# Double-buffered hidden activations and a reworked separate-wait helper in a fused attention plus expert-layer kernel

A Trainium2 kernel in raw Bass, reviewed for correctness before it was run.

## The reference

~~~python
import numpy as np
import jax
import jax.numpy as jnp
def _softmax(x, axis=-1):
    return jax.nn.softmax(x, axis=axis)
def _gelu(x):
    return jax.nn.gelu(x, approximate=True)
def _silu(x):
    return jax.nn.silu(x)
def _sigmoid(x):
    return jax.nn.sigmoid(x)
def _layernorm(x, axis=-1, eps=1e-05):
    m = jnp.mean(x, axis=axis, keepdims=True)
    v = jnp.var(x, axis=axis, keepdims=True)
    return (x - m) / jnp.sqrt(v + eps)
def _scatter_add(tgt, idx, src, axis=0):
    return tgt.at[idx].add(src)
def _segment_sum(src, seg, n):
    return jax.ops.segment_sum(src, seg, n)
kernel_name = 'mk_prb_d1_jaxref_r4_de97dd'
def setup_inputs(seed: int=0):
    np.random.seed(seed)
    _w = jnp.asarray
    def _L0_attn_setup():
        import jax, jax.numpy as jnp
        import numpy as np
        D_IN = 256
        D_OUT = 256
        key = jax.random.key(seed)
        kx, kq, kk, kv = jax.random.split(key, 4)
        B, S = (4, 512)
        scale = 1.0 / np.sqrt(D_IN)
        return {'x': jax.random.normal(kx, (B, S, D_IN), dtype=jnp.float32), 'Wq': jax.random.normal(kq, (D_IN, D_OUT), dtype=jnp.float32) * scale, 'Wk': jax.random.normal(kk, (D_IN, D_OUT), dtype=jnp.float32) * scale, 'Wv': jax.random.normal(kv, (D_IN, D_OUT), dtype=jnp.float32) * scale}
    _L0_attn_in = _L0_attn_setup()
    def _L0_ffn_setup():
        import jax, jax.numpy as jnp
        import numpy as np
        DMODEL = 256
        N_EXPERTS = 16
        EXPERT_SIZE = 64
        K = 4
        key = jax.random.key(seed)
        k1, k2, k3, k4 = jax.random.split(key, 4)
        std_sel = 1.0 / np.sqrt(DMODEL)
        std_val = 1.0 / np.sqrt(N_EXPERTS * EXPERT_SIZE)
        return {'x': jax.random.normal(k1, (4, 512, DMODEL), dtype=jnp.float32), 'expert_sel': jax.random.normal(k2, (N_EXPERTS, DMODEL), dtype=jnp.float32) * std_sel, 'keys': jax.random.normal(k3, (N_EXPERTS, DMODEL, EXPERT_SIZE), dtype=jnp.float32) * std_sel, 'values': jax.random.normal(k4, (N_EXPERTS, EXPERT_SIZE, DMODEL), dtype=jnp.float32) * std_val, 'route_scale': jnp.ones((1,), dtype=jnp.float32)}
    _L0_ffn_in = _L0_ffn_setup()
    _d = {'L0_attn_x': _L0_attn_in['x'], 'L0_attn_Wq': _L0_attn_in['Wq'], 'L0_attn_Wk': _L0_attn_in['Wk'], 'L0_attn_Wv': _L0_attn_in['Wv'], 'L0_ffn_expert_sel': _L0_ffn_in['expert_sel'], 'L0_ffn_keys': _L0_ffn_in['keys'], 'L0_ffn_values': _L0_ffn_in['values'], 'L0_ffn_route_scale': _L0_ffn_in['route_scale']}
    _x0 = _d['L0_attn_x']
    _d['L0_attn_x'] = jax.random.normal(jax.random.fold_in(jax.random.key(seed), 1), (16, 1024, 256), dtype=_x0.dtype)
    del _x0
    return _d
def reference(L0_attn_x, L0_attn_Wq, L0_attn_Wk, L0_attn_Wv, L0_ffn_expert_sel, L0_ffn_keys, L0_ffn_values, L0_ffn_route_scale):
    def _L0_attn_ref(x, Wq, Wk, Wv):
        import jax, jax.numpy as jnp
        import numpy as np
        D_IN = 256
        D_OUT = 256
        q = jnp.einsum('bsd,de->bse', x, Wq)
        k = jnp.einsum('bsd,de->bse', x, Wk)
        v = jnp.einsum('bsd,de->bse', x, Wv)
        S = x.shape[1]
        d_k = k.shape[-1]
        scores = jnp.einsum('bqe,bke->bqk', q, k) / jnp.sqrt(jnp.float32(d_k))
        causal = jnp.tril(jnp.ones((S, S), dtype=bool))
        scores = jnp.where(causal, scores, -jnp.inf)
        weights = jax.nn.softmax(scores, axis=-1)
        return jnp.einsum('bqk,bke->bqe', weights, v)
    def _L0_ffn_ref(x, expert_sel, keys, values, route_scale):
        import jax, jax.numpy as jnp
        import numpy as np
        DMODEL = 256
        N_EXPERTS = 16
        EXPERT_SIZE = 64
        K = 4
        sel_logits = jnp.einsum('btd,ed->bte', x, expert_sel)
        sel_probs = jax.nn.sigmoid(sel_logits)
        _, sel_index = jax.lax.top_k(sel_probs, K)
        sel_val = jnp.take_along_axis(sel_probs, sel_index, axis=-1)
        sel_val = sel_val / jnp.clip(sel_val.sum(-1, keepdims=True), 1e-09)
        sel_val = sel_val * route_scale
        scores_all = jax.nn.relu(jnp.einsum('btd,edh->bteh', x, keys))
        values_all = jnp.einsum('bteh,ehv->btev', scores_all, values)
        sel_idx_exp = sel_index[..., None]
        selected = jnp.take_along_axis(values_all, sel_idx_exp, axis=2)
        out = (selected * sel_val[..., None]).sum(axis=2)
        return out
    x = L0_attn_x
    xn = _layernorm(x, axis=-1)
    x = x + _L0_attn_ref(xn, L0_attn_Wq, L0_attn_Wk, L0_attn_Wv) + _L0_ffn_ref(xn, L0_ffn_expert_sel, L0_ffn_keys, L0_ffn_values, L0_ffn_route_scale)
    return x
_drawn_inputs = setup_inputs
def setup_inputs(seed=0):
    import zlib
    import numpy as np
    out = dict(_drawn_inputs(seed))
    spreads = {}
    factors = {}
    for name, (base, spread) in spreads.items():
        noise = np.random.default_rng([zlib.crc32(name.encode()), seed]).standard_normal(out[name].shape)
        drawn = base * np.exp(spread * noise) if base else spread * noise
        out[name] = jnp.asarray(drawn.astype(out[name].dtype))
    for name, factor in factors.items():
        out[name] = (out[name] * factor).astype(out[name].dtype)
    return out
~~~

## The kernel before

This version failed with a data race:

~~~text
RaceCondition: Single-core race (core 0)
WRITE(hid) without proper synchronization with prior op READ(hid) which is DVE instruction #192, but this WRITE is only synchronized with DVE instructions through #191.
Prior Instruction I-1643 : DVE TensorTensor wait:S[h_high]>=R[DVE_tmp_1637] out=[dt.float32r@h_lo_set:[[1024, 128], [1, 512]]] in=[dt.float32@hid_set:[[512, 128], [1, 512]], dt.float32@h_hi_set:[[1024, 128], [1, 512]]] op=AluOpType.subtract  update:S[h_low]++1
Current Instruction I-1669 : DVE TensorScalarPtr wait:S[up_full]>=R[DVE_tmp_1666] out=[dt.float32@hid_set:[[512, 128], [1, 512]]] in=[dt.float32@ps_u1_set:[[512, 128], [1, 512]], 0, dt.float32@gates_set+6656:[[8192, 128], [1, 512]]] op0=AluOpType.max reverse0=False op1=AluOpType.mult reverse1=False apply_transpose=False is_tensor_scalar_addr=False is_scalar_tensor_tensor=True is_tensor_tensor_scan=False negate_second_output=False  update:S[h_ready]++1
~~~

~~~python
from contextlib import ExitStack
import concourse.bass as bass
from concourse import mybir
P = 128
F32 = mybir.dt.float32
F32R = mybir.dt.float32r
ALU = mybir.AluOpType
ACT = mybir.ActivationFunctionType
AX = mybir.AxisListType
NB, S, D = 16, 1024, 256
NE, ES, TOPK = 16, 64, 4
HID = NE * ES
DC = D // P
NT = S // P
HC = HID // P
BLK = 256
NBLK = S // BLK
UPB = HC // 2
NU = NBLK * UPB
VW = D + NE
EPS = 1e-5
BIG = 3.0e38
def ring_jobs(prep, rest):
    jobs = []
    for i in range(NT):
        if prep:
            jobs += [("T", j) for j in T_AT.get(i, [])]
        jobs += [("PT", i, j) for j in range(i // 4 + 1)]
    return jobs + [s for s in rest if s[0] in "VQG"]
T_AT = {6: [0, 1], 7: [2, 3]}
STATS_AT = {2: [0, 1], 3: [2, 3], 4: [4, 5], 5: [6, 7]}
TAIL = ([("V", t) for t in range(4)] + [("U", 9)] + [("V", t) for t in range(4, 8)]
        + [("U", 10), ("U", 11), ("Q", 0), ("U", 12), ("G",), ("Q", 1), ("U", 13), ("U", 14),
           ("U", 15), ("Q", 2), ("Q", 3)])
TAIL_LAST = [("U", u) for u in range(9, NU)]
START_JOBS = ([("T", j) for j in range(4)] + [("V", t) for t in range(NT)]
              + [("Q", j) for j in range(4)] + [("G",)])
JOBS = ring_jobs(True, TAIL)
JOBS_LAST = ring_jobs(False, TAIL_LAST)
N0, N1 = len(START_JOBS), len(JOBS)
UPDATES = [("attn", 0), ("attn", 1), ("attn", 2), ("moe", 0), ("attn", 3), ("attn", 4), ("attn", 5),
           ("attn", 6), ("moe", 1), ("attn", 7), ("moe", 2), ("moe", 3)]
NUPD = len(UPDATES)
class Period:
    def __init__(self, turn, half, last=False):
        self.turn, self.half, self.last = turn, half, last
        self.par = half
        self.jobs = JOBS_LAST if last else JOBS
        self.tail = TAIL_LAST if last else TAIL
    def at(self, each, more):
        return self.turn * (2 * each) + (each * self.half + more)
    def row(self, ahead=0):
        return self.at(1, ahead)
    def bank(self, job):
        return (N0 + N1 * self.half + self.jobs.index(job)) % 2
    def filled(self, job):
        return self.at(N1, N0 + self.jobs.index(job) + 1)
    def rounded(self, job):
        return self.at(N1 - 1, N0 - 1 + self.index_no_gate(job) + 1)
    def index_no_gate(self, job):
        return [j for j in self.jobs if j[0] != "G"].index(job)
    def reusable(self, job):
        return self.at(N1, N0 + self.jobs.index(job) - 1)
    def update(self, u):
        return self.at(NUPD, 1 + UPDATES.index(u) + 1)
class Start(Period):
    def __init__(self):
        self.turn, self.half, self.last, self.par = 0, -1, False, 1
        self.jobs, self.tail = START_JOBS, []
    def at(self, each, more):
        return each * self.half + more
    def bank(self, job):
        return self.jobs.index(job) % 2
    def filled(self, job):
        return self.jobs.index(job) + 1
    def rounded(self, job):
        return self.index_no_gate(job) + 1
    def reusable(self, job):
        return self.jobs.index(job) - 1
def wait_apart(engine, sem, value, set_long_ago):
    if not isinstance(value, int):
        value = engine.snap(value)
    engine.wait_ge(set_long_ago, 1)
    engine.wait_ge(sem, value)
def key_split(i):
    ext = (i + 1) * P
    return (ext, 1) if ext <= 512 else (ext // 2, 2)
def build(nc, x, wqt, wkt, wvs, keys, values, route, ident_in, mask_in, out):
    ctx = ExitStack()
    with ctx:
        def sb(name, shape, dt=F32):
            return ctx.enter_context(nc.sbuf_tensor(name, shape, dt))
        def psum(name, shape):
            return ctx.enter_context(nc.psum_tensor(name, shape, F32))
        def sem(name):
            return ctx.enter_context(nc.semaphore(name))
        a_hi, a_lo = (sb(f"a_{s}", [P, DC, D], F32R) for s in ("hi", "lo"))
        wv_hi, wv_lo = (sb(f"wv_{s}", [P, DC, VW], F32R) for s in ("hi", "lo"))
        up_hi, up_lo = (sb(f"up_{s}", [P, DC, HID], F32R) for s in ("hi", "lo"))
        dn_hi, dn_lo = (sb(f"dn_{s}", [P, HC, D], F32R) for s in ("hi", "lo"))
        xbuf = sb("xbuf", [P, 2, NT, D])
        xn = sb("xn", [P, NT, D])
        xt_hi, xt_lo = (sb(f"xt_{s}", [P, 2, DC, S], F32R) for s in ("hi", "lo"))
        q_hi, q_lo = (sb(f"q_{s}", [P, DC, S], F32R) for s in ("hi", "lo"))
        v_hi, v_lo = (sb(f"v_{s}", [P, NT, D], F32R) for s in ("hi", "lo"))
        prob = sb("prob", [P, S])
        pt_hi, pt_lo = (sb(f"pt_{s}", [P, NT, P], F32R) for s in ("hi", "lo"))
        hid = sb("hid", [P, 2, BLK])
        h_hi, h_lo = (sb(f"h_{s}", [P, 2, 2, BLK], F32R) for s in ("hi", "lo"))
        gates = sb("gates", [P, NBLK, HC, BLK])
        ident = sb("ident", [P, P])
        mask = sb("mask", [P, P])
        stats = sb("stats", [P, NT, 6])
        meanvar = sb("meanvar", [P, NT, 2])
        vareps = sb("vareps", [P, NT])
        minus_half = sb("minus_half", [P, NT])
        rstd = sb("rstd", [P, NT])
        neg_max = sb("neg_max", [P, NT])
        row_sum = sb("row_sum", [P, NT])
        row_inv = sb("row_inv", [P, NT])
        e_logit = sb("e_logit", [P, NT, NE])
        e_plus = sb("e_plus", [P, NT, NE])
        sel_prob = sb("sel_prob", [P, NT, NE + 4])
        top8 = sb("top8", [P, NT, 8])
        others = sb("others", [P, NT, NE + 4])
        chosen = sb("chosen", [P, NT, NE])
        gate_sum = sb("gate_sum", [P, NT])
        gate_max = sb("gate_max", [P, NT])
        gate_inv = sb("gate_inv", [P, NT])
        gate_scale = sb("gate_scale", [P, NT])
        gate_tok = sb("gate_tok", [P, NT, NE])
        gate_t = sb("gate_t", [P, P])
        route_sb = sb("route_sb", [P, 1])
        raw = gates[:].rearrange("p a b c -> p (a b c)")
        cut = [0]
        def stage(n):
            cut[0] += n
            return raw[:, cut[0] - n:cut[0]]
        wqt_raw = stage(DC * D).rearrange("p (c n) -> p c n", c=DC)
        wkt_raw = stage(DC * D).rearrange("p (c n) -> p c n", c=DC)
        a_raw = stage(DC * D)
        wvs_raw = stage(DC * VW)
        up_raw = stage(DC * HID)
        dn_raw = stage(HC * D)
        ps_s = psum("ps_s", [P, 2, 512])
        ps_ring = [psum(f"ps_ring{i}", [P, 512]) for i in range(2)]
        ps_pv = psum("ps_pv", [P, 512])
        ps_acc = psum("ps_acc", [P, 2, D])
        ps_u = [psum(f"ps_u{i}", [P, 2, BLK]) for i in range(2)]
        gate_dram = nc.dram_tensor("gate_scratch", (NE, S), F32, kind="Internal").ap()
        x_in = sem("x_in")
        wq_in = sem("wq_in")
        wv_in = sem("wv_in")
        up_in = sem("up_in")
        dn_in = sem("dn_in")
        const_in = sem("const_in")
        consts_set = sem("consts_set")
        a_full = sem("a_full")
        a_scaled = sem("a_scaled")
        w_hi = sem("w_hi")
        w_lo = sem("w_lo")
        stats_done = sem("stats_done")
        aggr_done = sem("aggr_done")
        var_ready = sem("var_ready")
        rstd_ready = sem("rstd_ready")
        xn_ready = sem("xn_ready")
        ring_full = sem("ring_full")
        ring_hi = sem("ring_hi")
        ring_free = sem("ring_free")
        scores_full = sem("scores_full")
        diag_masked = sem("diag_masked")
        max_ready = sem("max_ready")
        exp_done = sem("exp_done")
        inv_ready = sem("inv_ready")
        pv_full = sem("pv_full")
        up_full = sem("up_full")
        h_ready = sem("h_ready")
        h_high = sem("h_high")
        h_low = sem("h_low")
        acc_full = sem("acc_full")
        x_updates = sem("x_updates")
        choice = sem("choice")
        gates_ready = sem("gates_ready")
        scratch_in = sem("scratch_in")
        gates_in = [sem(f"gates_in{k}") for k in range(NBLK)]
        stored = sem("stored")
        N_CHOICE = 10
        rows = x.rearrange("b (t p) d -> b p t d", p=P)
        out_rows = out.rearrange("b (t p) d -> b p t d", p=P)
        def one_row(view, n):
            return view[bass.ds(n, 1)].rearrange("b p t d -> p (b t) d")
        block = ctx.enter_context(nc.Block())
        def periods(engine, body):
            with engine.Fori(0, NB // 2 - 1) as turn:
                body(Period(turn, 0))
                body(Period(turn, 1))
            body(Period(NB // 2 - 1, 0))
            body(Period(NB // 2 - 1, 1, last=True))
        @block.sync
        def _(sp):
            sp.sem_inc(stored, 1)
            sp.dma_start(xbuf[:, 0], one_row(rows, 0)).then_inc(x_in, 16)
            sp.dma_start(wqt_raw, wqt.rearrange("(c p) n -> p c n", p=P)).then_inc(wq_in, 16)
            sp.dma_start(wkt_raw, wkt.rearrange("(c p) n -> p c n", p=P)).then_inc(wq_in, 16)
            sp.dma_start(ident[:], ident_in).then_inc(const_in, 16)
            sp.dma_start(mask[:], mask_in).then_inc(const_in, 16)
            sp.dma_start(route_sb[:], route.to_broadcast([P, 1])).then_inc(const_in, 16)
            sp.dma_start(wvs_raw.rearrange("p (c n) -> p c n", c=DC),
                         wvs.rearrange("(c p) n -> p c n", p=P)).then_inc(wv_in, 16)
            sp.dma_start(up_raw.rearrange("p (c n) -> p c n", c=DC),
                         keys.rearrange("(c p) n -> p c n", p=P)).then_inc(up_in, 16)
            sp.dma_start(dn_raw.rearrange("p (c n) -> p c n", c=HC),
                         values.rearrange("(c p) n -> p c n", p=P)).then_inc(dn_in, 16)
            def spread_gates(q, k):
                for half in range(2):
                    src = gate_dram.rearrange("(c h) s -> h c s", h=2)[half:half + 1, :,
                                                                       k * BLK:(k + 1) * BLK]
                    sp.dma_start(gates[half * ES:(half + 1) * ES, k],
                                 src.to_broadcast([ES, HC, BLK])).then_inc(gates_in[k], 16)
            def write_gates(q):
                sp.wait_ge(ring_free, q.filled(("G",)))
                for t in range(NT):
                    sp.dma_start(gate_dram[:, t * P:(t + 1) * P],
                                 gate_t[t * NE:(t + 1) * NE, :]).then_inc(scratch_in, 16)
            start = Start()
            write_gates(start)
            sp.wait_ge(w_lo, 4)
            sp.wait_ge(scratch_in, 16 * NT)
            for k in range(NBLK):
                spread_gates(start, k)
            def period(q):
                if not q.last:
                    sp.wait_ge(stored, q.at(16 * NBLK, 1))
                    sp.dma_start(xbuf[:, 1 - q.par], one_row(rows, q.row(1))).then_inc(x_in, 16)
                def store(k):
                    sp.wait_ge(x_updates, q.update(("moe", k)))
                    sp.dma_start(one_row(out_rows, q.row())[:, 2 * k:2 * k + 2],
                                 xbuf[:, q.par, 2 * k:2 * k + 2]).then_inc(stored, 16)
                for k in range(3):
                    store(k)
                if not q.last:
                    for k in range(NBLK):
                        wait_apart(sp, gates_in[k], q.at(32, 32), scratch_in)
                    write_gates(q)
                    sp.wait_ge(scratch_in, q.at(16 * NT, 32 * NT))
                    for k in range(NBLK):
                        sp.wait_ge(h_ready, q.at(NU, 2 + UPB * (k + 1)))
                        spread_gates(q, k)
                store(3)
            periods(sp, period)
            sp.wait_ge(stored, 16 * NBLK * NB + 1)
        @block.gpsimd
        def _(pool):
            def normalise(q):
                n = q.at(1, 2)
                pool.wait_ge(var_ready, n)
                nc.gpsimd.tensor_tensor(rstd[:], vareps[:], minus_half[:], ALU.pow).then_inc(rstd_ready, 1)
                wait_apart(pool, rstd_ready, n, consts_set)
                for t in range(NT):
                    nc.gpsimd.tensor_scalar(xn[:, t], xbuf[:, 1 - q.par, t], meanvar[:, t, 0:1],
                                            rstd[:, t:t + 1], ALU.subtract, ALU.mult).then_inc(xn_ready, 1)
            normalise(Start())
            periods(pool, lambda q: None if q.last else normalise(q))
        @block.scalar
        def _(act):
            act.sem_inc(exp_done, 1)
            def copy(to, of):
                return nc.scalar.activation(to, of, ACT.Copy)
            act.wait_ge(a_full, 1)
            nc.scalar.activation(a_raw, ps_u[0][:].rearrange("p a b -> p (a b)"), ACT.Copy,
                                 scale=D ** -0.5).then_inc(a_scaled, 1)
            act.wait_ge(a_scaled, 1)
            copy(a_hi[:].rearrange("p a b -> p (a b)"), a_raw).then_inc(w_hi, 1)
            act.wait_ge(wv_in, 16)
            copy(wv_hi[:].rearrange("p a b -> p (a b)"), wvs_raw).then_inc(w_hi, 1)
            def round_job(q, job):
                kind, bank = job[0], ps_ring[q.bank(job)]
                to = 1 - q.par
                act.wait_ge(ring_full, q.filled(job))
                if kind == "T":
                    j = job[1]
                    ins = copy(xt_hi[:, to, :, j * BLK:(j + 1) * BLK],
                               bank[:].rearrange("p (c s) -> p c s", c=DC))
                elif kind == "PT":
                    i, j = job[1:]
                    n = min(4, i + 1 - 4 * j)
                    ins = copy(pt_hi[:, 4 * j:4 * j + n].rearrange("p a b -> p (a b)"), bank[:, 0:n * P])
                elif kind == "V":
                    t = job[1]
                    copy(v_hi[:, t], bank[:, 0:D])
                    ins = nc.scalar.activation(e_logit[:, t], bank[:, D:VW], ACT.Exp, scale=-1.0)
                else:
                    o, s = job[1] % 2, job[1] // 2
                    ins = copy(q_hi[:, o, s * 512:(s + 1) * 512], bank[:])
                ins.then_inc(ring_hi, 1)
            def round_unit(q, u):
                act.wait_ge(h_ready, q.at(NU, 2 + u + 1))
                copy(h_hi[:, u % 2], hid[:]).then_inc(h_high, 1)
            start = Start()
            for job in START_JOBS[:4]:
                round_job(start, job)
            act.wait_ge(up_in, 16)
            copy(up_hi[:].rearrange("p a b -> p (a b)"), up_raw).then_inc(w_hi, 1)
            act.wait_ge(dn_in, 16)
            copy(dn_hi[:].rearrange("p a b -> p (a b)"), dn_raw).then_inc(w_hi, 1)
            for job in START_JOBS[4:]:
                if job[0] != "G":
                    round_job(start, job)
            def period(q):
                for i in range(NT):
                    n, banks = key_split(i)
                    act.wait_ge(max_ready, q.at(NT, i + 1))
                    nc.scalar.activation(prob[:, 0:n * banks].rearrange("p (a b) -> p a b", a=banks),
                                         ps_s[:, 0:banks, 0:n], ACT.Exp, bias=neg_max[:, i:i + 1],
                                         accum_out=row_sum[:, i:i + 1]).then_inc(exp_done, 1)
                    round_unit(q, i)
                    if not q.last:
                        for j in T_AT.get(i, []):
                            round_job(q, ("T", j))
                    for j in range(i // 4 + 1):
                        round_job(q, ("PT", i, j))
                round_unit(q, 8)
                for s in q.tail:
                    if s[0] == "U":
                        round_unit(q, s[1])
                    elif s[0] != "G":
                        round_job(q, s)
            periods(act, period)
        @block.vector
        def _(dve):
            dve.sem_inc(h_ready, 2)
            dve.sem_inc(x_updates, 1)
            nc.vector.memset(minus_half[:], -0.5)
            nc.vector.memset(sel_prob[:, :, NE:NE + 4], -1.0).then_inc(consts_set, 1)
            def statistics(q, tiles):
                dve.wait_ge(x_in, q.at(16, 32))
                for t in tiles:
                    nc.vector.bn_stats(stats[:, t], xbuf[:, 1 - q.par, t]).then_inc(stats_done, 1)
                for t in tiles:
                    wait_apart(dve, stats_done, q.at(NT, NT + t + 1), consts_set)
                    nc.vector.bn_aggr(meanvar[:, t], stats[:, t]).then_inc(aggr_done, 1)
                if NT - 1 in tiles:
                    dve.wait_ge(aggr_done, q.at(NT, 2 * NT))
                    nc.vector.tensor_scalar(vareps[:], meanvar[:, :, 1], EPS, None,
                                            ALU.add).then_inc(var_ready, 1)
            def take_low(q, job):
                kind, bank = job[0], ps_ring[q.bank(job)]
                to = 1 - q.par
                if kind == "G":
                    dve.wait_ge(ring_full, q.filled(job))
                    if not isinstance(q, Start):
                        dve.wait_ge(scratch_in, q.at(16 * NT, 16 * NT))
                    nc.vector.tensor_copy(gate_t[:], bank[:, 0:P]).then_inc(ring_free, 1)
                    return
                dve.wait_ge(ring_hi, q.rounded(job))
                if kind == "T":
                    j = job[1]
                    at = (slice(None), to, slice(None), slice(j * BLK, (j + 1) * BLK))
                    lo, src, hi = xt_lo[at], bank[:].rearrange("p (c s) -> p c s", c=DC), xt_hi[at]
                elif kind == "PT":
                    i, j = job[1:]
                    n = min(4, i + 1 - 4 * j)
                    lo = pt_lo[:, 4 * j:4 * j + n].rearrange("p a b -> p (a b)")
                    hi = pt_hi[:, 4 * j:4 * j + n].rearrange("p a b -> p (a b)")
                    src = bank[:, 0:n * P]
                elif kind == "V":
                    t = job[1]
                    lo, src, hi = v_lo[:, t], bank[:, 0:D], v_hi[:, t]
                else:
                    o, s = job[1] % 2, job[1] // 2
                    at = (slice(None), o, slice(s * 512, (s + 1) * 512))
                    lo, src, hi = q_lo[at], bank[:], q_hi[at]
                nc.vector.tensor_tensor(lo, src, hi.bitcast(F32), ALU.subtract).then_inc(ring_free, 1)
            def gated(q, u):
                k, c = u // UPB, 2 * (u % UPB)
                dve.wait_ge(up_full, q.at(NU, u + 1))
                if u % UPB == 0:
                    dve.wait_ge(gates_in[k], q.at(32, 32))
                nc.vector.scalar_tensor_tensor(
                    out=hid[:].rearrange("p a b -> p (a b)"),
                    in0=ps_u[u % 2][:].rearrange("p a b -> p (a b)"), scalar=0.0,
                    in1=gates[:, k, c:c + 2].rearrange("p a b -> p (a b)"),
                    op0=ALU.max, op1=ALU.mult).then_inc(h_ready, 1)
            def unit_low(q, u):
                dve.wait_ge(h_high, q.at(NU, u + 1))
                nc.vector.tensor_tensor(h_lo[:, u % 2], hid[:], h_hi[:, u % 2].bitcast(F32),
                                        ALU.subtract).then_inc(h_low, 1)
            def add_experts(q, k):
                dve.wait_ge(acc_full, q.at(NBLK, k + 1))
                dve.wait_ge(x_updates, q.update(("moe", k)) - 1)
                xs = xbuf[:, q.par, 2 * k:2 * k + 2]
                nc.vector.tensor_tensor(xs, ps_acc[:], xs, ALU.add).then_inc(x_updates, 1)
            def add_attention(q, i):
                dve.wait_ge(exp_done, q.at(NT, 1 + i + 1))
                nc.vector.reciprocal(row_inv[:, i:i + 1], row_sum[:, i:i + 1]).then_inc(inv_ready, 1)
                dve.wait_ge(inv_ready, q.at(NT, i + 1))
                dve.wait_ge(pv_full, q.at(NT, i + 1))
                dve.wait_ge(x_updates, q.update(("attn", i)) - 1)
                xs = xbuf[:, q.par, i]
                nc.vector.scalar_tensor_tensor(out=xs, in0=ps_pv[:, 0:D], scalar=row_inv[:, i:i + 1],
                                               in1=xs, op0=ALU.mult, op1=ALU.add).then_inc(x_updates, 1)
            def row_max(q, i):
                n, banks = key_split(i)
                dve.wait_ge(scores_full, q.at(NT, i + 1))
                diag = ps_s[:, banks - 1, n - P:n]
                nc.vector.tensor_tensor(diag, diag, mask[:], ALU.min).then_inc(diag_masked, 1)
                dve.wait_ge(diag_masked, q.at(NT, i + 1))
                nc.vector.tensor_reduce(neg_max[:, i:i + 1], ps_s[:, 0:banks, 0:n], AX.XY, ALU.max,
                                        negate=True).then_inc(max_ready, 1)
            def choose(q, part):
                done = [0 if part == 0 else 3]
                def link(ins):
                    done[0] += 1
                    ins.then_inc(choice, 1)
                    wait_apart(dve, choice, q.at(N_CHOICE, N_CHOICE + done[0]), consts_set)
                if part == 0:
                    link(nc.vector.tensor_scalar(e_plus[:], e_logit[:], 1.0, None, ALU.add))
                    link(nc.vector.reciprocal(sel_prob[:, :, 0:NE], e_plus[:]))
                    for t in range(NT):
                        ins = nc.vector.max(top8[:, t], sel_prob[:, t, 0:NE])
                    link(ins)
                    return
                link(nc.vector.memset(top8[:, :, TOPK:8], -1.0))
                for t in range(NT):
                    ins = nc.vector.match_replace(out=others[:, t], in_to_replace=top8[:, t],
                                                  in_values=sel_prob[:, t], imm_value=0.0)
                link(ins)
                link(nc.vector.tensor_tensor(chosen[:], sel_prob[:, :, 0:NE], others[:, :, 0:NE],
                                             ALU.subtract))
                link(nc.vector.tensor_reduce(gate_sum[:], chosen[:], AX.X, ALU.add))
                link(nc.vector.tensor_scalar(gate_max[:], gate_sum[:], 1e-9, None, ALU.max))
                link(nc.vector.reciprocal(gate_inv[:], gate_max[:]))
                link(nc.vector.tensor_scalar(gate_scale[:], gate_inv[:], route_sb[:, 0:1], None, ALU.mult))
                nc.vector.tensor_tensor(gate_tok[:], chosen[:],
                                        gate_scale[:].unsqueeze(2).to_broadcast([P, NT, NE]),
                                        ALU.mult).then_inc(gates_ready, 1)
            def weight_low(n, lo, src, hi):
                dve.wait_ge(w_hi, n)
                nc.vector.tensor_tensor(lo, src, hi.bitcast(F32), ALU.subtract).then_inc(w_lo, 1)
            start = Start()
            statistics(start, range(NT))
            flat = lambda a: a[:].rearrange("p a b -> p (a b)")
            weight_low(1, flat(a_lo), a_raw, flat(a_hi))
            weight_low(2, flat(wv_lo), wvs_raw, flat(wv_hi))
            for job in START_JOBS[:4]:
                take_low(start, job)
            weight_low(3, flat(up_lo), up_raw, flat(up_hi))
            weight_low(4, flat(dn_lo), dn_raw, flat(dn_hi))
            dve.wait_ge(const_in, 48)
            dve.wait_ge(consts_set, 1)
            for job in START_JOBS[4:]:
                if job == ("G",):
                    choose(start, 0)
                    choose(start, 1)
                take_low(start, job)
            def period(q):
                for i in range(NT):
                    row_max(q, i)
                    gated(q, i)
                    if not q.last and i in STATS_AT:
                        statistics(q, STATS_AT[i])
                    unit_low(q, i)
                    if i == 4:
                        add_experts(q, 0)
                    if not q.last:
                        for j in T_AT.get(i, []):
                            take_low(q, ("T", j))
                    if i:
                        add_attention(q, i - 1)
                    for j in range(i // 4 + 1):
                        take_low(q, ("PT", i, j))
                gated(q, 8)
                unit_low(q, 8)
                add_experts(q, 1)
                add_attention(q, 7)
                for s in q.tail:
                    if s[0] == "U":
                        gated(q, s[1])
                        unit_low(q, s[1])
                        if s[1] == 12:
                            add_experts(q, 2)
                        if not q.last and s[1] in (10, 11):
                            choose(q, s[1] - 10)
                    else:
                        take_low(q, s)
                add_experts(q, 3)
            periods(dve, period)
        @block.tensor
        def _(pe):
            def three(out_ap, pairs):
                n = len(pairs)
                for m, (s_hi, s_lo, m_hi, m_lo) in enumerate(pairs):
                    nc.tensor.matmul(out_ap, s_hi, m_hi, start=(m == 0), stop=False)
                    nc.tensor.matmul(out_ap, s_hi, m_lo, start=False, stop=False)
                    ins = nc.tensor.matmul(out_ap, s_lo, m_hi, start=False, stop=(m == n - 1))
                return ins
            def ring(q, job):
                kind, bank = job[0], ps_ring[q.bank(job)]
                to = 1 - q.par
                if not (isinstance(q, Start) and q.jobs.index(job) < 2):
                    pe.wait_ge(ring_free, q.reusable(job))
                if kind == "T":
                    j = job[1]
                    pe.wait_ge(xn_ready, q.at(NT, NT + 2 * j + 2))
                    for c in range(DC):
                        for t in range(2):
                            ins = nc.tensor.transpose(bank[:, c * BLK + t * P:c * BLK + (t + 1) * P],
                                                      xn[:, 2 * j + t, c * P:(c + 1) * P], ident[:])
                elif kind == "PT":
                    i, j = job[1:]
                    pe.wait_ge(exp_done, q.at(NT, 1 + i + 1))
                    for m in range(min(4, i + 1 - 4 * j)):
                        kt = 4 * j + m
                        ins = nc.tensor.transpose(bank[:, m * P:(m + 1) * P],
                                                  prob[:, kt * P:(kt + 1) * P], ident[:])
                elif kind == "V":
                    t = job[1]
                    if t == 0:
                        pe.wait_ge(ring_free, q.filled(("T", 3)))
                    tok = slice(t * P, (t + 1) * P)
                    ins = three(bank[:, 0:VW], [(xt_hi[:, to, c, tok], xt_lo[:, to, c, tok],
                                                 wv_hi[:, c], wv_lo[:, c]) for c in range(DC)])
                elif kind == "Q":
                    o, s = job[1] % 2, job[1] // 2
                    och, tok = slice(o * P, (o + 1) * P), slice(s * 512, (s + 1) * 512)
                    ins = three(bank[:], [(a_hi[:, c, och], a_lo[:, c, och],
                                           xt_hi[:, to, c, tok], xt_lo[:, to, c, tok]) for c in range(DC)])
                else:
                    pe.wait_ge(gates_ready, q.at(1, 2))
                    ins = nc.tensor.transpose(bank[:, 0:P], gate_tok[:].rearrange("p t e -> p (t e)"),
                                              ident[:])
                ins.then_inc(ring_full, 1)
            def scores(q, i):
                pe.wait_ge(exp_done, q.at(NT, 1 + i))
                n, banks = key_split(i)
                qs = slice(i * P, (i + 1) * P)
                for b in range(banks):
                    ks = slice(b * n, b * n + max(n, 256))
                    ins = three(ps_s[:, b, 0:max(n, 256)],
                                [(q_hi[:, c, qs], q_lo[:, c, qs],
                                  xt_hi[:, q.par, c, ks], xt_lo[:, q.par, c, ks]) for c in range(DC)])
                ins.then_inc(scores_full, 1)
            def attend(q, i):
                pe.wait_ge(ring_free, q.filled(("PT", i, i // 4)))
                pe.wait_ge(x_updates, q.update(("attn", i - 1)) if i else q.at(NUPD, 1))
                three(ps_pv[:, 0:D], [(pt_hi[:, kt], pt_lo[:, kt], v_hi[:, kt], v_lo[:, kt])
                                      for kt in range(i + 1)]).then_inc(pv_full, 1)
            def up(q, u):
                pe.wait_ge(h_ready, q.at(NU, u + 1))
                tok = slice(u // UPB * BLK, (u // UPB + 1) * BLK)
                for m in range(2):
                    hc = 2 * (u % UPB) + m
                    hs = slice(hc * P, (hc + 1) * P)
                    ins = three(ps_u[u % 2][:, m], [(up_hi[:, c, hs], up_lo[:, c, hs],
                                                     xt_hi[:, q.par, c, tok], xt_lo[:, q.par, c, tok])
                                                    for c in range(DC)])
                ins.then_inc(up_full, 1)
            def down(q, u):
                k = u // UPB
                pe.wait_ge(h_low, q.at(NU, u + 1))
                if u % UPB == 0:
                    pe.wait_ge(x_updates, q.update(("moe", k - 1)) if k else q.at(NUPD, 1))
                for m in range(2):
                    hc = 2 * (u % UPB) + m
                    for t in range(2):
                        ts = slice(t * P, (t + 1) * P)
                        first = u % UPB == 0 and m == 0 and t == 0
                        final = u % UPB == UPB - 1 and m == 1
                        hi, lo = h_hi[:, u % 2, m, ts], h_lo[:, u % 2, m, ts]
                        nc.tensor.matmul(ps_acc[:, t], hi, dn_hi[:, hc], start=first, stop=False,
                                         skip_group_check=True)
                        nc.tensor.matmul(ps_acc[:, t], hi, dn_lo[:, hc], start=False, stop=False,
                                         skip_group_check=True)
                        ins = nc.tensor.matmul(ps_acc[:, t], lo, dn_hi[:, hc], start=False, stop=final,
                                               skip_group_check=True)
                if u % UPB == UPB - 1:
                    ins.then_inc(acc_full, 1)
            def unit(q, u):
                up(q, u)
                if u:
                    down(q, u - 1)
            pe.wait_ge(wq_in, 32)
            for o in range(DC):
                for c in range(DC):
                    ins = nc.tensor.matmul(ps_u[0][:, o], wqt_raw[:, c, o * P:(o + 1) * P], wkt_raw[:, c],
                                           start=(c == 0), stop=(c == DC - 1))
            ins.then_inc(a_full, 1)
            pe.wait_ge(const_in, 48)
            start = Start()
            for job in START_JOBS:
                if job == ("V", 0):
                    pe.wait_ge(w_lo, 2)
                ring(start, job)
            pe.wait_ge(w_lo, 4)
            def period(q):
                pe.wait_ge(ring_free, q.at(N1, N0))
                for i in range(NT):
                    scores(q, i)
                    unit(q, i)
                    if not q.last:
                        for j in T_AT.get(i, []):
                            ring(q, ("T", j))
                    if i:
                        attend(q, i - 1)
                    for j in range(i // 4 + 1):
                        ring(q, ("PT", i, j))
                unit(q, 8)
                attend(q, 7)
                for s in q.tail:
                    if s[0] == "U":
                        unit(q, s[1])
                    else:
                        ring(q, s)
                down(q, NU - 1)
            periods(pe, period)
def kernel(**inputs):
    import numpy as np
    import concourse.bacc as bacc
    from concourse.bass_utils import run_bass_kernel_spmd
    def laid(name):
        return np.asarray(inputs[name])
    arrays = {
        "x": laid("L0_attn_x"),
        "wqt": laid("L0_attn_Wq").T,
        "wkt": laid("L0_attn_Wk").T,
        "wvs": np.concatenate([laid("L0_attn_Wv"), laid("L0_ffn_expert_sel").T], axis=1),
        "keys": laid("L0_ffn_keys").transpose(1, 0, 2).reshape(D, HID),
        "values": laid("L0_ffn_values").reshape(HID, D),
        "route": laid("L0_ffn_route_scale").reshape(1, 1),
        "ident": np.eye(P, dtype=np.float32),
        "mask": np.where(np.tri(P, dtype=bool), np.float32(BIG), np.float32(-BIG)),
    }
    arrays = {k: np.ascontiguousarray(a) for k, a in arrays.items()}
    nc = bacc.Bacc("TRN2", target_bir_lowering=False, num_devices=1)
    args = [nc.dram_tensor(f"in_{k}", a.shape, mybir.dt.from_np(a.dtype), kind="ExternalInput").ap()
            for k, a in arrays.items()]
    out = nc.dram_tensor("out_0", (NB, S, D), F32, kind="ExternalOutput").ap()
    build(nc, *args, out)
    r = run_bass_kernel_spmd(nc, [{f"in_{k}": a for k, a in arrays.items()}], core_ids=[0])
    return r.results[0]["out_0"]
~~~

## The change

The kernel runs layernorm, causal attention and a top-4 expert layer over 16 batch rows, with hand-written semaphores across all five engines. This version gives `hid` two slots chosen by `u % 2`, so the Vector engine can produce one unit's gated activations while the previous unit's slot is still being split into high and low parts. It also rewrites `wait_apart` so that each such wait is followed by an increment of a new semaphore, `passed`, and uses it for the `scratch_in` wait on the sync engine too.

~~~diff
--- before.py
+++ after.py
@@ -76,13 +76,11 @@
     def rounded(self, job):
         return self.index_no_gate(job) + 1
     def reusable(self, job):
         return self.jobs.index(job) - 1
-def wait_apart(engine, sem, value, set_long_ago):
-    if not isinstance(value, int):
-        value = engine.snap(value)
-    engine.wait_ge(set_long_ago, 1)
+def wait_apart(engine, sem, value, passed):
     engine.wait_ge(sem, value)
+    engine.sem_inc(passed, 1)
 def key_split(i):
     ext = (i + 1) * P
     return (ext, 1) if ext <= 512 else (ext // 2, 2)
 def build(nc, x, wqt, wkt, wvs, keys, values, route, ident_in, mask_in, out):
@@ -104,9 +102,9 @@
         q_hi, q_lo = (sb(f"q_{s}", [P, DC, S], F32R) for s in ("hi", "lo"))
         v_hi, v_lo = (sb(f"v_{s}", [P, NT, D], F32R) for s in ("hi", "lo"))
         prob = sb("prob", [P, S])
         pt_hi, pt_lo = (sb(f"pt_{s}", [P, NT, P], F32R) for s in ("hi", "lo"))
-        hid = sb("hid", [P, 2, BLK])
+        hid = sb("hid", [P, 2, 2, BLK])
         h_hi, h_lo = (sb(f"h_{s}", [P, 2, 2, BLK], F32R) for s in ("hi", "lo"))
         gates = sb("gates", [P, NBLK, HC, BLK])
         ident = sb("ident", [P, P])
         mask = sb("mask", [P, P])
@@ -183,8 +181,9 @@
         gates_ready = sem("gates_ready")
         scratch_in = sem("scratch_in")
         gates_in = [sem(f"gates_in{k}") for k in range(NBLK)]
         stored = sem("stored")
+        passed = sem("passed")
         N_CHOICE = 10
         rows = x.rearrange("b (t p) d -> b p t d", p=P)
         out_rows = out.rearrange("b (t p) d -> b p t d", p=P)
         def one_row(view, n):
@@ -239,11 +238,11 @@
                 for k in range(3):
                     store(k)
                 if not q.last:
                     for k in range(NBLK):
-                        wait_apart(sp, gates_in[k], q.at(32, 32), scratch_in)
+                        wait_apart(sp, gates_in[k], q.at(32, 32), passed)
                     write_gates(q)
-                    sp.wait_ge(scratch_in, q.at(16 * NT, 32 * NT))
+                    wait_apart(sp, scratch_in, q.at(16 * NT, 32 * NT), passed)
                     for k in range(NBLK):
                         sp.wait_ge(h_ready, q.at(NU, 2 + UPB * (k + 1)))
                         spread_gates(q, k)
                 store(3)
@@ -254,9 +253,9 @@
             def normalise(q):
                 n = q.at(1, 2)
                 pool.wait_ge(var_ready, n)
                 nc.gpsimd.tensor_tensor(rstd[:], vareps[:], minus_half[:], ALU.pow).then_inc(rstd_ready, 1)
-                wait_apart(pool, rstd_ready, n, consts_set)
+                wait_apart(pool, rstd_ready, n, passed)
                 for t in range(NT):
                     nc.gpsimd.tensor_scalar(xn[:, t], xbuf[:, 1 - q.par, t], meanvar[:, t, 0:1],
                                             rstd[:, t:t + 1], ALU.subtract, ALU.mult).then_inc(xn_ready, 1)
             normalise(Start())
@@ -294,9 +293,9 @@
                     ins = copy(q_hi[:, o, s * 512:(s + 1) * 512], bank[:])
                 ins.then_inc(ring_hi, 1)
             def round_unit(q, u):
                 act.wait_ge(h_ready, q.at(NU, 2 + u + 1))
-                copy(h_hi[:, u % 2], hid[:]).then_inc(h_high, 1)
+                copy(h_hi[:, u % 2], hid[:, u % 2]).then_inc(h_high, 1)
             start = Start()
             for job in START_JOBS[:4]:
                 round_job(start, job)
             act.wait_ge(up_in, 16)
@@ -336,9 +335,9 @@
                 dve.wait_ge(x_in, q.at(16, 32))
                 for t in tiles:
                     nc.vector.bn_stats(stats[:, t], xbuf[:, 1 - q.par, t]).then_inc(stats_done, 1)
                 for t in tiles:
-                    wait_apart(dve, stats_done, q.at(NT, NT + t + 1), consts_set)
+                    wait_apart(dve, stats_done, q.at(NT, NT + t + 1), passed)
                     nc.vector.bn_aggr(meanvar[:, t], stats[:, t]).then_inc(aggr_done, 1)
                 if NT - 1 in tiles:
                     dve.wait_ge(aggr_done, q.at(NT, 2 * NT))
                     nc.vector.tensor_scalar(vareps[:], meanvar[:, :, 1], EPS, None,
@@ -376,15 +375,15 @@
                 dve.wait_ge(up_full, q.at(NU, u + 1))
                 if u % UPB == 0:
                     dve.wait_ge(gates_in[k], q.at(32, 32))
                 nc.vector.scalar_tensor_tensor(
-                    out=hid[:].rearrange("p a b -> p (a b)"),
+                    out=hid[:, u % 2].rearrange("p a b -> p (a b)"),
                     in0=ps_u[u % 2][:].rearrange("p a b -> p (a b)"), scalar=0.0,
                     in1=gates[:, k, c:c + 2].rearrange("p a b -> p (a b)"),
                     op0=ALU.max, op1=ALU.mult).then_inc(h_ready, 1)
             def unit_low(q, u):
                 dve.wait_ge(h_high, q.at(NU, u + 1))
-                nc.vector.tensor_tensor(h_lo[:, u % 2], hid[:], h_hi[:, u % 2].bitcast(F32),
+                nc.vector.tensor_tensor(h_lo[:, u % 2], hid[:, u % 2], h_hi[:, u % 2].bitcast(F32),
                                         ALU.subtract).then_inc(h_low, 1)
             def add_experts(q, k):
                 dve.wait_ge(acc_full, q.at(NBLK, k + 1))
                 dve.wait_ge(x_updates, q.update(("moe", k)) - 1)
@@ -411,9 +410,9 @@
                 done = [0 if part == 0 else 3]
                 def link(ins):
                     done[0] += 1
                     ins.then_inc(choice, 1)
-                    wait_apart(dve, choice, q.at(N_CHOICE, N_CHOICE + done[0]), consts_set)
+                    wait_apart(dve, choice, q.at(N_CHOICE, N_CHOICE + done[0]), passed)
                 if part == 0:
                     link(nc.vector.tensor_scalar(e_plus[:], e_logit[:], 1.0, None, ALU.add))
                     link(nc.vector.reciprocal(sel_prob[:, :, 0:NE], e_plus[:]))
                     for t in range(NT):
~~~

## The check

The check is the build for the chip, then a run in the instruction-level simulator with its race detector on. The run must end, and the outputs must be finite and agree with the reference within bounds. The ways it can end:

A. it passes
B. a data race: two accesses to the same memory (SBUF, PSUM or DRAM) that nothing orders, a PSUM bank conflict among them
C. a semaphore race: a wait that different increments can meet, or an increment or clear that is not ordered with a wait and can change what the wait sees
D. deadlock or hang: instructions wait on each other for ever, whether the build finds the cycle, the simulator stops, or the run times out
E. NaN or inf turns up in an output or on the way
F. wrong values: finite, but they differ from the reference by more than the check allows
G. a read of memory that was never written or still holds another tile's data, or an access out of bounds
H. the build refuses the kernel: no space, an operand or instruction that the hardware rules do not allow, or a check of the builder such as low-precision accumulation
I. the chip stops the program with an error

## The review, before the run

**`hid`, the earlier race.** `gated(u)` now writes `hid[:, u % 2]`, last read by `unit_low(u-2)` and by ScalarE in `round_unit(u-2)`.
- `gated(u)` waits `up_full >= u+1`. TensorE's order is `up(u-1), down(u-2), up(u)`, and `down(u-2)` waits `h_low >= u-1`, which is `unit_low(u-2)`.
- For u=13 the prior users of slot 1 are `gated(11)` and `unit_low(11)`, both covered.
- The ScalarE read is covered because `unit_low(u-2)` waited on `h_high`.
- At a row boundary, `down(15)` precedes the next `up(0)`, so both slots are clear.
- TAIL_LAST runs units 9 to 15 back to back, and the same argument holds.
- All three uses were changed together, and the shapes match `h_hi[:, u % 2]`, `[P, 2, BLK]`.

**`h_hi`, `h_lo`, `ps_u`.** `up_full(u)` follows the matmuls of `down(u-2)`, so the h slots are free. `up(u)` waits `h_ready >= u+1`; with the initial 2, that means `gated(u-2)` has read its bank.

**`wait_apart`.** The wait still precedes the consumer on the same engine.
- Dropping `consts_set` is harmless. VectorE still has `dve.wait_ge(consts_set, 1)` before the start row's choice. GpSimd's read of `minus_half` follows `var_ready`, incremented by a later VectorE instruction.
- Dropping `snap` leaves expressions of the form every other wait uses.
- `passed` is raised by the sync engine, GpSimd and VectorE with no mutual order, but nothing waits on it. It totals 75 + 16 + 288 = 379.
- It is the first semaphore here raised from three engines, so it deserves the least trust.

**Counts.**
- `ring_free`: N0=17, N1=29, one increment per job. `ring_hi` omits G, giving 16 and 28.
- `choice`: 3 + 7 = 10 = N_CHOICE.
- `x_updates`: VectorE's order is attn0-2, moe0, attn3-6, moe1, attn7, moe2, moe3, which matches `UPDATES`.
- `gates_in[k]`: 32 at the start plus 15·32 = 512, exactly what row 15 waits for.
- `scratch_in` ends at 2048, and the row-14 wait is 128·14 + 256 = 2048.
- `stored` ends at 1025, the final wait.

**DMA reuse.**
- `gate_dram` is rewritten only after all four `gates_in` waits and is read after `scratch_in`.
- `gates[:, k]` is refilled after `gated(4k+3)` through `h_ready`.
- `gate_t` is overwritten after VectorE's own `scratch_in` wait.
- `xbuf[1-par]` is reloaded after `stored` covers the previous row.

**Other same-engine hazards, including rows past the earlier failure.**
- `pt_lo`: `ring_full` of PT(i) follows `attend(i-1)`.
- `stats`: closed by `aggr_done`.
- `row_inv`: closed by later `x_updates` waits.
- `chosen`, `gate_scale`: closed by `gates_ready`, then job G.
- `rstd`, `xn`, `meanvar`: closed by the T-job chain before the next `var_ready`.

**PSUM.** The eight banks are 2 + 2 + 1 + 1 + 2. In `ps_acc`, only the first matmul of a block sets start. As the Trainium skill's PSUM page describes, this clears the bits of the whole bank, so the t=1 half overwrites correctly. `down(4k)` waits for the previous block's read.

**Deadlock.** Job order agrees on all engines. `add_experts(k)` needs `down(4k+3)`, issued in `unit(4k+4)` or, for k=3, at the row's end. G needs `choose(1)`, which VectorE reaches at unit 11 without needing G. At row end `down(15)` precedes the next row's ring wait.

**Space.** `hid` grows by 2 KiB. The total is about 190 KiB per partition, under the roughly 208 KiB on the SBUF page.

**Numerics.** Three-product splits keep near-fp32 accuracy. Masked scores are finite and their exponentials are 0. A routing flip needs a near-tie and should be rare.

Chances: A 65%, B 11%, C 8%, D 5%, E 1%, F 4%, G 1%, H 4%, I 1%.

Forecast: A

## The result

The version passed the check.

## Why

The earlier run decides the main point. It failed on `WRITE(hid)` against `READ(hid)`, both on the Vector engine. Program order on the Vector engine alone therefore does not order two such accesses for the detector.

The printed instructions identify the units. The write uses `gates_set+6656` and `ps_u1_set`. In elements, 6656 = 3·2048 + 2·256, so k=3 and c=2, which is u=13. The read writes `h_lo_set` at offset 0, an even slot, and the preceding unit is 12. So `gated(13)` overwrote the single `hid` that `unit_low(12)` was still reading.

No wait covered that pair. `up_full` of unit 13 follows `down(11)`, which waits only for `unit_low(11)`. Ring job `("Q", 1)`, between the two units, is held only until `("Q", 0)` is drained, which comes before unit 12. Most earlier neighbours are ordered by other waits of the Vector engine on its own work, such as `diag_masked`, `inv_ready` and `choice`. Between units 12 and 13 the one such wait, on `x_updates` in `add_experts(2)`, reaches back only to `add_attention(7)`, which ran before unit 9.

With `hid[:, u % 2]` the same chain suffices, because the last reader of the slot is now two units back. TensorE runs `up(q, u)` and then `down(q, u - 1)`, so `up_full` of unit 13 implies `unit_low(11)`. The line `pe.wait_ge(h_low, q.at(NU, u + 1))` carries this. ScalarE's read is covered too, since `unit_low` first waits on `h_high`. The same holds in `TAIL_LAST`, where units run back to back.

Two slips would have broken it (neither run):
- Choosing the slot by `(u // 2) % 2` gives units 12 and 13 the same slot, and the printed race returns.
- Issuing `up` of a unit before `down` of the unit two back removes the `h_low` step from the chain.

In `wait_apart`, each wait keeps its semaphore and value and still stands before its consumer. The removed `consts_set` waits protected nothing that is not covered elsewhere: the Vector engine keeps `dve.wait_ge(consts_set, 1)`, and GpSimd's read of `minus_half` follows `var_ready`.

The semaphore `passed` is raised by three engines, 75 + 16 + 288 = 379 times. Other waits order these increments: GpSimd's follows `var_ready`, those in `choose` follow the T jobs that need `xn_ready`, and the sync engine's fall between `store(2)` and the `gates_in` refill that the next row's `gated(0)` waits for. No instruction waits on it, so no wait can be met by the wrong increment. A wait on an intermediate value of `passed` would have to rest on that order (not run).

The DMA counts close exactly. The `scratch_in` wait of row 14 asks for 128·14 + 256 = 2048, the final total. `gates_in[k]` ends at 32 + 15·32 = 512, which row 15 waits for. The last `stored` wait is 1025.

In `ps_acc`, `first` is true for one matmul per block. The other half of the bank then finds cleared bits and is overwritten. Setting start on the t=1 half as well would clear the t=0 half's bits after its first sums (not run).

The evidence does not settle whether the `wait_apart` rewrite was needed. The earlier run stopped at the `hid` race, and neither half of the change was run alone. The margin by which the outputs agree is not printed.

## On a chip

The Trainium skill's page "ScalarE: Activation LUTs" reports a measured error of up to 165 ULP for `exp` on inputs in [1,2), and `e_logit` feeds the top-4 choice, where a near-tie could go the other way. The chip accuracy of the float32r high and low products, and run time, rest on nothing shown.

## The review in hindsight

The forecast was right. The deciding step was following `up_full` back through TensorE's order: "`down(u-2)` waits `h_low >= u-1`, which is `unit_low(u-2)`". With the bullet's point on the row boundary, that shows that two slots are enough for every unit and across row ends. The totals for `scratch_in`, `gates_in` and `stored` match their last waits, and nothing waits on `passed`.

There are two gaps. The review used u=13 without showing how it follows from `gates_set+6656`, and did not say why units 12 and 13 were the first pair to fail. That reading shows which neighbouring units were already ordered by other waits, and that `TAIL_LAST` has several pairs without one. It would have tied the argument to the printed fault.

Naming `passed` as the place of least trust was reasonable, but "with no mutual order" was wrong: the chains through `var_ready`, `xn_ready`, `x_updates` and `gates_in` order its increments. The review's own remark that "nothing waits on it" was enough to close it.

## What to carry to other kernels

When a second slot is added to cure a race between instructions on one engine, find the wait that covers the reader two uses back, and check that every producer and consumer picks the slot by the same index. Decode the offsets in the tool message to learn which trip failed, since other trips may be ordered only by unrelated waits. For a new semaphore raised from several engines, look first for waits on it. Then trace whether other waits order its increments. In this run, increments from three engines that nothing waited on did no harm.
